# A change to a kernel

A Trainium2 kernel in raw Bass. Each change is traced through the code before it is run; then its result is given, and at the end why.

## The inputs

From the reference program:

~~~python
kernel_name = 'mk_dlrm_tower_d1_rec_r8_7f5029'
~~~

The reference program's inputs, by name, type and shape:

~~~text
dense_ctx: float32 [512, 16]
ids: int32 [512, 39]
tbl_0: float32 [125000, 32]
tbl_1: float32 [1000, 32]
tbl_2: float32 [1250, 32]
tbl_3: float32 [1000, 32]
tbl_4: float32 [1250, 32]
tbl_5: float32 [1250, 32]
tbl_6: float32 [12500, 32]
tbl_7: float32 [1250, 32]
tbl_8: float32 [1250, 32]
tbl_9: float32 [125000, 32]
tbl_10: float32 [1250, 32]
tbl_11: float32 [12500, 32]
tbl_12: float32 [1250, 32]
tbl_13: float32 [12500, 32]
tbl_14: float32 [12500, 32]
tbl_15: float32 [125000, 32]
tbl_16: float32 [1250, 32]
tbl_17: float32 [1000, 32]
tbl_18: float32 [125000, 32]
tbl_19: float32 [125000, 32]
tbl_20: float32 [1250, 32]
tbl_21: float32 [1250, 32]
tbl_22: float32 [12500, 32]
tbl_23: float32 [1250, 32]
tbl_24: float32 [1000, 32]
tbl_25: float32 [12500, 32]
tbl_26: float32 [1000, 32]
tbl_27: float32 [12500, 32]
tbl_28: float32 [1000, 32]
tbl_29: float32 [125000, 32]
tbl_30: float32 [1000, 32]
tbl_31: float32 [12500, 32]
tbl_32: float32 [1250, 32]
tbl_33: float32 [1250, 32]
tbl_34: float32 [1000, 32]
tbl_35: float32 [1250, 32]
tbl_36: float32 [12500, 32]
tbl_37: float32 [12500, 32]
tbl_38: float32 [1000, 32]
W_top1: float32 [757, 512]
b_top1: float32 [512]
W_top2: float32 [512, 256]
b_top2: float32 [256]
W_top3: float32 [256, 1]
L0_rec_w: float32 [32, 741, 32]
~~~

## The kernel

This version passes the check below.

~~~python
import concourse.bass as bass
from concourse import mybir
from contextlib import ExitStack
F = 39
D = 32
B = 512
P = 128
BT = B // P
Q = P // D
NBLK = (F + Q - 1) // Q
ROWS = [125000, 1000, 1250, 1000, 1250, 1250, 12500, 1250, 1250, 125000, 1250, 12500, 1250, 12500, 12500, 125000, 1250,
        1000, 125000, 125000, 1250, 1250, 12500, 1250, 1000, 12500, 1000, 12500, 1000, 125000, 1000, 12500, 1250, 1250,
        1000, 1250, 12500, 12500, 1000]
KH = 125
ORDER = sorted(range(F), key=lambda f: ROWS[f])[:Q]
ORDER += [f for f in range(F) if f not in ORDER]
J = max(ROWS[f] for f in ORDER[:Q]) // KH
NPAIR = F * (F - 1) // 2
DENSE = 16
H1, H2 = 512, 256
def pair_index(i, j):
    return i * F - i * (i + 1) // 2 + (j - i - 1)
def plan():
    chunks = []
    for f in range(F):
        n = f // Q
        cross = [(m, [(f, tuple(range(Q)))]) for m in range(n)]
        for m in range(0, n - 1, 2):
            chunks.append((f, cross[m:m + 2]))
        if n % 2:
            if f % 2:
                chunks.append((f, [(n - 1, [(f - 1, tuple(range(Q)))]), cross[n - 1]]))
            elif f == F - 1:
                chunks.append((f, [cross[n - 1], (n, [(Q * n + 1, (0,)), (Q * n + 2, (1,)), (Q * n, (2,))])]))
        if f % Q == Q - 1:
            a = Q * n
            chunks.append((f, [(n, [(a + 1, (0, 2, 3))]), (n, [(a + 2, (0,)), (a, (3,)), (a + 3, (2,))])]))
    return chunks
CHUNKS = plan()
TILES = [t for _, tiles in CHUNKS for t in tiles]
PARTS = [(m, f, qs) for m, parts in TILES for f, qs in parts]
NT, NW = len(TILES), len(PARTS)
FIRST_TILE = [sum(len(t) for _, t in CHUNKS[:k]) for k in range(len(CHUNKS) + 1)]
FIRST_PART = [sum(len(p) for _, t in CHUNKS[:k] for _, p in t) for k in range(len(CHUNKS) + 1)]
PIECE = 15
NPIECE = (NW + PIECE - 1) // PIECE
WC = PIECE * P // Q
ROWS_T = P // Q
KT = (NT + ROWS_T - 1) // ROWS_T
NBATCH = (NT + Q - 1) // Q
TBUF, WRING, EHL, NAT = 3, 3, 3, 3
PRODS = 5
NFIRST = 21
FLUSH = (2, 4, 5)
def z_row(t, q):
    return t // ROWS_T, D * (t % Q) + Q * ((t % ROWS_T) // Q) + q
def batch_of(t):
    return t // Q
def last_chunk_of(batch):
    last = min(Q * batch + Q, NT) - 1
    return next(k for k in range(len(CHUNKS)) if FIRST_TILE[k + 1] > last)
def steps():
    out = [("table",), ("onehot", 0), ("table low",), ("onehot", 1)]
    for j in range(J):
        if j + 2 < J:
            out.append(("onehot", j + 2))
        out.append(("slice", j))
        if j == 0:
            out.append(("consts",))
    out += [("weights", 0), ("picked",), ("weights", 1), ("hot low",)]
    piece = 2
    layer1 = [(done, (use, m)) for use, done in enumerate(FLUSH) for m in range(H1 // P)]
    next_layer1 = 0
    first_use = [next((k for k, c in enumerate(CHUNKS) if any(g == f for _, p in c[1] for g, _ in p)), len(CHUNKS))
                 for f in range(F)]
    need = [min(first_use[f:]) for f in range(F)]
    split, stack = Q, 0
    def stacked():
        nonlocal stack
        out.append(("feature", stack))
        stack += 1
        if stack > Q and (stack % Q == 0 or stack == F):
            out.append(("block", (stack - 1) // Q))
    for k in range(len(CHUNKS)):
        while split < F and need[split] <= k + AHEAD_SPLIT:
            if split - stack >= EHL - 1:
                stacked()
            else:
                out.append(("split", split))
                split += 1
        while stack < F and need[stack] <= k + AHEAD_STACK:
            stacked()
        if piece < NPIECE and k % W_CHUNKS == 0:
            out.append(("weights", piece))
            piece += 1
        out.append(("chunk", k))
        if layer1 and k >= max(last_chunk_of(layer1[0][0] * ROWS_T // Q - 1) + 5, next_layer1):
            out.append(("layer1", *layer1.pop(0)[1]))
            next_layer1 = k + LAYER1_GAP
    for _, unit in layer1:
        out.append(("layer1", *unit))
    return out
LAYER1_GAP = 3
TOP_AT = 30
W_CHUNKS = 2
WBUF = 2
AHEAD_SPLIT = 5
AHEAD_STACK = 3
STEPS = steps()
SPARE = [s for s in STEPS if s[0] in ("feature", "block", "layer1")]
USE = {s: n for n, s in enumerate(SPARE)}
EARLY = sum(s in USE for s in STEPS[:STEPS.index(("chunk", 0))])
def bank_of(n):
    return 0 if n >= EARLY else n % (1 + 2 * TBUF)
def use_before(n):
    return max((m for m in range(n) if bank_of(m) == bank_of(n)), default=None)
def tower(nc, dense_t, ids_t, tables, hot_ids, hot_rows, pick_c, w_dense, w1_z, w1_dense, b1_t, w2_t, b2_t, w3_t, ident_c, select_c, out):
    fp32 = mybir.dt.float32
    fp32r = mybir.dt.float32r
    bf16 = mybir.dt.bfloat16
    fp16 = mybir.dt.float16
    int32 = mybir.dt.int32
    ALU = mybir.AluOpType
    ACT = mybir.ActivationFunctionType
    w_split = nc.dram_tensor("w_split", (NPIECE, 2, P, WC), fp32, kind="Internal").ap()
    ctx = ExitStack()
    with ctx:
        def sb(name, shape, dt=fp32):
            return ctx.enter_context(nc.sbuf_tensor(name, shape, dt))
        def sem(name):
            return ctx.enter_context(nc.semaphore(name))
        ids = sb("ids_sb", [P, (F - Q) * BT], mybir.dt.int32)
        e_nat = sb("e_nat", [P, NAT, BT, Q, D])
        e_parts = sb("e_parts", [P, EHL, BT, 2, 2, D], fp32r)
        e_stack_first = sb("e_stack_first", [P, NFIRST, B], fp32r)
        e_blk = sb("e_blk", [P, NBLK, B])
        w_raw = sb("w_raw", [P, WBUF, WC])
        w_parts = sb("w_parts", [P, WBUF, 2, WC], fp32r)
        w_ring = sb("w_ring", [P, WRING, PIECE, P], fp32r)
        prod = sb("prod", [P, PRODS, 2, B])
        z = sb("z", [P, KT, B])
        w1 = sb("w1", [P, KT, H1])
        w1d = sb("w1d", [DENSE, H1])
        dense = sb("dense", [DENSE, B])
        w2 = sb("w2", [P, H1 // P, H2])
        w3 = sb("w3", [P, H2 // P])
        b1 = sb("b1", [P, H1 // P])
        b2 = sb("b2", [P, H2 // P])
        h1 = sb("h1", [P, H1 // P, B])
        h2 = prod[:, 0]
        y = prod[0:1, 1, 0, :]
        ident = sb("ident", [P, P])
        select = sb("select", [P, 2 * D - Q])
        ident_r = sb("ident_r", [P, P], fp32r)
        with ExitStack() as early:
            def early_sb(name, shape, dt):
                return early.enter_context(nc.sbuf_tensor(name, shape, dt))
            table = early_sb("table", [KH, Q, J, D], fp32)
            table_parts = early_sb("table_parts", [KH, 3, Q, J, D], bf16)
            hot_ids_16 = early_sb("hot_ids_16", [KH, Q * B], fp16)
            row_of = early_sb("row_of", [KH, J], fp32)
            pick_in = early_sb("pick_in", [P, 2, P], fp32)
            pick = early_sb("pick", [P, 2, P], fp32r)
            e_high_t = early_sb("e_high_t", [P, B], fp32r)
            e_low_t = early_sb("e_low_t", [P, B], fp32r)
        e_stack_late = sb("e_stack_late", [P, F - NFIRST, B], fp32r)
        hot_ids_in = h1[0:KH].rearrange("p a b -> p (a b)").bitcast(int32)
        onehot = z[0:KH].rearrange("p a b -> p (a b)").bitcast(bf16).rearrange("p (a b) -> p a b", a=KT // 2)
        def e_stack(f):
            return e_stack_first[:, f, :] if f < NFIRST else e_stack_late[:, f - NFIRST, :]
        t_ps = [ctx.enter_context(nc.psum_tensor(f"t_ps{i}", [P, 2, B], fp32)) for i in range(TBUF)]
        z_ps = ctx.enter_context(nc.psum_tensor("z_ps", [P, B], fp32))
        spare = ctx.enter_context(nc.psum_tensor("spare", [P, B], fp32))
        h1_ps = [t_ps[m // 2][:, m % 2, :] for m in range(H1 // P)]
        h2_ps = [t_ps[2][:, m, :] for m in range(H2 // P)]
        y_ps = z_ps[0:1, :]
        ids_in = sem("ids_in")
        row_of_in = sem("row_of_in")
        consts_in = sem("consts_in")
        top_in = sem("top_in")
        table_in = sem("table_in")
        hot_ids_arrived = sem("hot_ids_arrived")
        pick_ready = sem("pick_ready")
        table_high = sem("table_high")
        table_rest = sem("table_rest")
        table_mid = sem("table_mid")
        table_low = sem("table_low")
        hot_ids_ready = sem("hot_ids_ready")
        onehot_ready = sem("onehot_ready")
        onehot_used = sem("onehot_used")
        picked_out = sem("picked_out")
        hot_high = sem("hot_high")
        hot_low = sem("hot_low")
        gathered = [sem(f"gathered{f}") for f in range(F)]
        pad_zeroed = sem("pad_zeroed")
        e_high = sem("e_high")
        e_low = sem("e_low")
        spare_filled = sem("spare_filled")
        spare_out = sem("spare_out")
        w_raw_in = [sem(f"w_raw_in{i}") for i in range(WBUF)]
        w_high = sem("w_high")
        w_low = sem("w_low")
        w_saved = [sem(f"w_saved{i}") for i in range(WBUF)]
        w_loaded = [sem(f"w_loaded{i}") for i in range(WRING)]
        t_ready = sem("t_ready")
        prod_ready = sem("prod_ready")
        summed = sem("summed")
        z_out = sem("z_out")
        h1_sum = sem("h1_sum")
        h1_added = sem("h1_added")
        h1_ready = sem("h1_ready")
        h2_sum = sem("h2_sum")
        h2_ready = sem("h2_ready")
        y_sum = sem("y_sum")
        y_ready = sem("y_ready")
        y_stored = sem("y_stored")
        def bank(step):
            at = bank_of(USE[step]) - 1
            return spare[:] if at < 0 else t_ps[at // 2][:, at % 2, :]
        def rows_twice(f):
            rows = e_nat[:, f // Q % NAT, :, f % Q, :]
            return bass.AP(rows.tensor, rows.offset, [rows.ap[0], rows.ap[1], [0, 2], rows.ap[2]])
        block = ctx.enter_context(nc.Block())
        @block.gpsimd
        def _(pool):
            nc.gpsimd.memset(e_blk[P - D:P, NBLK - 1, :], 0.0).then_inc(pad_zeroed, 1)
            pool.wait_ge(ids_in, 16)
            def gather(f):
                if f % Q == 0 and f // Q > NAT:
                    pool.wait_ge(spare_filled, USE["block", f // Q - NAT] + 1)
                for bt in range(BT):
                    at = (f - Q) * BT + bt
                    pool.indirect_dma_start(
                        out=e_nat[:, f // Q % NAT, bt, f % Q, :], out_offset=None, in_=tables[ORDER[f]],
                        in_offset=bass.IndirectOffsetOnAxis(ap=ids[:, at:at + 1], axis=0),
                    ).then_inc(gathered[f], 16)
            for f in range(Q, F):
                gather(f)
        @block.sync
        def _(sp):
            def raw(i):
                sp.dma_start(w_raw[:, i % WBUF, :], w_dense[i]).then_inc(w_raw_in[i % WBUF], 16)
            def load(i):
                sp.wait_ge(w_saved[i % WBUF], 16 * (i // WBUF + 1))
                if i >= WRING:
                    last = PIECE * (i - WRING + 1)
                    sp.wait_ge(t_ready, next(k for k in range(len(CHUNKS)) if FIRST_PART[k + 1] >= last) + 1)
                for s in range(2):
                    piece = w_split[i, s]
                    twice = bass.AP(piece.tensor, piece.offset, [[0, 2], [Q * WC, D], [1, Q * WC]])
                    sp.dma_start(w_ring[2 * D * s:2 * D * (s + 1), i % WRING].bitcast(fp32).rearrange("p a b -> p (a b)"),
                                 twice).then_inc(w_loaded[i % WRING], 16)
            sp.dma_start(ids[:], ids_t).then_inc(ids_in, 16)
            for q in range(Q):
                sp.dma_start(table[:, q], tables[ORDER[q]].rearrange("(p j) x -> p j x", p=KH)).then_inc(table_in, 16)
            every = bass.AP(hot_ids.tensor, hot_ids.offset, [[0, KH], [1, Q * B]])
            sp.dma_start(hot_ids_in, every).then_inc(hot_ids_arrived, 16)
            sp.dma_start(row_of[:], hot_rows).then_inc(row_of_in, 16)
            sp.dma_start(pick_in[:], pick_c).then_inc(consts_in, 16)
            sp.dma_start(ident[:], ident_c).then_inc(consts_in, 16)
            sp.dma_start(select[:], select_c).then_inc(consts_in, 16)
            raw(0)
            raw(1)
            loaded = 0
            for step in STEPS:
                if step[0] == "weights":
                    i = step[1]
                    sp.wait_ge(w_high, i + 1)
                    sp.wait_ge(w_low, i + 1)
                    sp.dma_start(w_split[i].rearrange("s p x -> p s x"),
                                 w_parts[:, i % WBUF].bitcast(fp32)).then_inc(w_saved[i % WBUF], 16)
                    if i + WBUF < NPIECE:
                        raw(i + WBUF)
                    if loaded < min(i, WRING):
                        load(loaded)
                        loaded += 1
                elif step[0] == "chunk":
                    if WRING <= loaded < NPIECE and FIRST_PART[step[1]] >= PIECE * (loaded - WRING + 1):
                        load(loaded)
                        loaded += 1
                    if step[1] == TOP_AT:
                        sp.wait_ge(hot_ids_ready, 1)
                        for tile, source in ((w1, w1_z), (w1d, w1_dense), (dense, dense_t), (w2, w2_t), (w3, w3_t),
                                             (b1, b1_t), (b2, b2_t)):
                            sp.dma_start(tile[:], source).then_inc(top_in, 16)
            sp.wait_ge(y_ready, 1)
            sp.dma_start(out.rearrange("b o -> o b"), y).then_inc(y_stored, 16)
            sp.wait_ge(y_stored, 16)
        @block.scalar
        def _(act):
            z_taken = 0
            top_waited = False
            def take_z():
                nonlocal z_taken
                last = min(ROWS_T // Q * (z_taken + 1), NBATCH)
                act.wait_ge(summed, last)
                nc.scalar.copy(z[:, z_taken, :], z_ps[:]).then_inc(z_out, 1)
                z_taken += 1
            for step in STEPS:
                if step[0] == "weights":
                    i = step[1]
                    act.wait_ge(w_raw_in[i % WBUF], 16 * (i // WBUF + 1))
                    if i >= WBUF:
                        act.wait_ge(w_saved[i % WBUF], 16 * (i // WBUF))
                    nc.scalar.copy(w_parts[:, i % WBUF, 0, :], w_raw[:, i % WBUF, :]).then_inc(w_high, 1)
                elif step[0] == "split":
                    f = step[1]
                    act.wait_ge(gathered[f], 16 * BT)
                    if f - Q >= EHL:
                        act.wait_ge(spare_filled, USE["feature", f - EHL] + 1)
                    nc.scalar.copy(e_parts[:, f % EHL, :, :, 0, :], rows_twice(f)).then_inc(e_high, 1)
                elif step[0] == "feature":
                    f = step[1]
                    act.wait_ge(spare_filled, USE[step] + 1)
                    nc.scalar.copy(e_stack(f), bank(step)).then_inc(spare_out, 1)
                elif step[0] == "table":
                    act.wait_ge(table_in, 16 * Q)
                    nc.scalar.copy(table_parts[:, 0], table[:]).then_inc(table_high, 1)
                    act.wait_ge(table_rest, 1)
                    nc.scalar.copy(table_parts[:, 1], table[:]).then_inc(table_mid, 1)
                elif step[0] == "picked":
                    act.wait_ge(onehot_used, J)
                    nc.scalar.copy(e_blk[:, 0, :], z_ps[:]).then_inc(picked_out, 1)
                    nc.scalar.copy(e_high_t[:], z_ps[:]).then_inc(hot_high, 1)
                elif step[0] == "block":
                    n = step[1]
                    rows = min(F - Q * n, Q) * D
                    act.wait_ge(spare_filled, USE[step] + 1)
                    nc.scalar.copy(e_blk[0:rows, n, :], bank(step)[0:rows, :]).then_inc(spare_out, 1)
                elif step[0] == "layer1" and step[1] == 0:
                    m = step[2]
                    if not top_waited:
                        act.wait_ge(top_in, 16 * 7)
                        top_waited = True
                    act.wait_ge(spare_filled, USE[step] + 1)
                    nc.scalar.activation(h1[:, m, :], spare[:], ACT.Identity, bias=b1[:, m:m + 1]).then_inc(spare_out, 1)
                elif step[0] == "chunk":
                    if z_taken < KT - 1 and step[1] >= last_chunk_of(ROWS_T // Q * (z_taken + 1) - 1) + 3:
                        take_z()
            while z_taken < KT:
                take_z()
            for m in range(H1 // P):
                act.wait_ge(h1_added, m + 1)
                nc.scalar.activation(h1[:, m, :], h1[:, m, :], ACT.Relu).then_inc(h1_ready, 1)
            for m in range(H2 // P):
                act.wait_ge(h2_sum, m + 1)
                nc.scalar.activation(h2[:, m, :], h2_ps[m], ACT.Relu, bias=b2[:, m:m + 1]).then_inc(h2_ready, 1)
            act.wait_ge(y_sum, 1)
            nc.scalar.copy(y, y_ps).then_inc(y_ready, 1)
        @block.vector
        def _(dve):
            dve.wait_ge(pad_zeroed, 1)
            seen = set()
            for step in STEPS:
                if step[0] == "table":
                    dve.wait_ge(table_high, 1)
                    nc.vector.tensor_tensor(table[:], table[:], table_parts[:, 0], ALU.subtract).then_inc(table_rest, 1)
                    dve.wait_ge(hot_ids_arrived, 16)
                    nc.vector.tensor_copy(hot_ids_16[:], hot_ids_in).then_inc(hot_ids_ready, 1)
                    dve.wait_ge(row_of_in, 16)
                elif step[0] == "onehot":
                    j = step[1]
                    dve.wait_ge(hot_ids_ready, 1)
                    if j >= KT // 2:
                        dve.wait_ge(onehot_used, j - KT // 2 + 1)
                    nc.vector.tensor_scalar(onehot[:, j % (KT // 2), :], hot_ids_16[:], row_of[:, j:j + 1], None,
                                            ALU.is_equal).then_inc(onehot_ready, 1)
                elif step[0] == "table low":
                    dve.wait_ge(table_mid, 1)
                    nc.vector.tensor_tensor(table_parts[:, 2], table[:], table_parts[:, 1],
                                            ALU.subtract).then_inc(table_low, 1)
                elif step[0] == "consts":
                    dve.wait_ge(consts_in, 16 * 3)
                    nc.vector.tensor_copy(ident_r[:], ident[:])
                    nc.vector.tensor_copy(pick[:], pick_in[:]).then_inc(pick_ready, 1)
                elif step[0] == "hot low":
                    dve.wait_ge(hot_high, 1)
                    nc.vector.tensor_tensor(e_low_t[:], e_blk[:, 0, :], e_high_t[:].bitcast(fp32),
                                            ALU.subtract).then_inc(hot_low, 1)
                elif step[0] == "weights":
                    i = step[1]
                    dve.wait_ge(w_high, i + 1)
                    nc.vector.tensor_tensor(w_parts[:, i % WBUF, 1, :], w_raw[:, i % WBUF, :],
                                            w_parts[:, i % WBUF, 0, :].bitcast(fp32), ALU.subtract).then_inc(w_low, 1)
                elif step[0] == "split":
                    f = step[1]
                    dve.wait_ge(e_high, f - Q + 1)
                    nc.vector.tensor_tensor(e_parts[:, f % EHL, :, :, 1, :], rows_twice(f),
                                            e_parts[:, f % EHL, :, :, 0, :].bitcast(fp32), ALU.subtract).then_inc(e_low, 1)
                elif step[0] == "chunk":
                    k = step[1]
                    tiles = CHUNKS[k][1]
                    first, n = tiles[0][0], len(tiles)
                    by = e_blk[:, first:first + 2, :]
                    if tiles[-1][0] == first:
                        by = e_blk[:, first:first + 1, :].to_broadcast([P, n, B])
                    dve.wait_ge(t_ready, k + 1)
                    for m in sorted({m for m, _ in tiles} - seen):
                        if m == 0:
                            dve.wait_ge(picked_out, 1)
                        else:
                            dve.wait_ge(spare_out, USE["block", m] + 1)
                        seen.add(m)
                    if k >= PRODS:
                        dve.wait_ge(summed, batch_of(FIRST_TILE[k - PRODS + 1] - 1) + 1)
                    nc.vector.tensor_tensor(prod[:, k % PRODS, 0:n, :], t_ps[k % TBUF][:, 0:n, :], by,
                                            ALU.mult).then_inc(prod_ready, 1)
                elif step[0] == "layer1" and step[1] > 0:
                    m = step[2]
                    dve.wait_ge(spare_filled, USE[step] + 1)
                    nc.vector.tensor_tensor(h1[:, m, :], spare[:], h1[:, m, :], ALU.add).then_inc(spare_out, 1)
            for m in range(H1 // P):
                dve.wait_ge(h1_sum, m + 1)
                nc.vector.tensor_tensor(h1[:, m, :], h1_ps[m], h1[:, m, :], ALU.add).then_inc(h1_added, 1)
        @block.tensor
        def _(pe):
            batches = 0
            def sums(upto):
                nonlocal batches
                while batches < NBATCH and last_chunk_of(batches) < upto:
                    b = batches
                    pe.wait_ge(prod_ready, last_chunk_of(b) + 1)
                    per = ROWS_T // Q
                    if b == 0:
                        pe.wait_ge(hot_high, 1)
                    elif b % per == 0:
                        pe.wait_ge(z_out, b // per)
                    for t in range(Q * b, min(Q * b + Q, NT)):
                        k = next(k for k in range(len(CHUNKS)) if FIRST_TILE[k + 1] > t)
                        g, at = t % Q, Q * (b % per)
                        last = nc.tensor.matmul(z_ps[D * g:D * (g + 1), :], select[:, D - Q - at:2 * D - Q - at],
                                                prod[:, k % PRODS, t - FIRST_TILE[k], :],
                                                start=(b % per == 0), stop=(b % per == per - 1 or t + Q >= NT))
                    last.then_inc(summed, 1)
                    batches += 1
            def spare_free(step):
                if use_before(USE[step]) is not None:
                    pe.wait_ge(spare_out, use_before(USE[step]) + 1)
            stacks = 0
            top_waited = False
            for step in STEPS:
                if step[0] == "slice":
                    j = step[1]
                    if j == 0:
                        pe.wait_ge(table_low, 1)
                    pe.wait_ge(onehot_ready, j + 1)
                    for i in range(3):
                        for q in range(Q):
                            last = nc.tensor.matmul(z_ps[D * q:D * (q + 1), :], table_parts[:, i, q, j, :],
                                                    onehot[:, j % (KT // 2), q * B:(q + 1) * B],
                                                    start=(j == 0 and i == 0), stop=(j == J - 1 and i == 2))
                    last.then_inc(onehot_used, 1)
                elif step[0] == "feature" and step[1] < Q:
                    f = step[1]
                    if f == 0:
                        pe.wait_ge(pick_ready, 1)
                        pe.wait_ge(hot_low, 1)
                    spare_free(step)
                    rows = slice(D * (f % Q), D * (f % Q + 1))
                    nc.tensor.matmul(bank(step), pick[rows, 0, :], e_high_t[rows, :], start=True, stop=False)
                    nc.tensor.matmul(bank(step), pick[rows, 1, :], e_low_t[rows, :], start=False,
                                     stop=True).then_inc(spare_filled, 1)
                elif step[0] == "feature":
                    f = step[1]
                    pe.wait_ge(e_low, f - Q + 1)
                    spare_free(step)
                    for bt in range(BT):
                        parts = e_parts[:, f % EHL, bt].rearrange("p r s x -> p (r s x)")
                        last = nc.tensor.matmul(bank(step)[:, bt * P:(bt + 1) * P], parts, ident_r[:], start=True, stop=True)
                    last.then_inc(spare_filled, 1)
                elif step[0] == "block":
                    n = step[1]
                    fs = min(F - Q * n, Q)
                    spare_free(step)
                    for bt in range(BT):
                        last = nc.tensor.transpose(bank(step)[0:fs * D, bt * P:(bt + 1) * P],
                                                   e_nat[:, n % NAT, bt, 0:fs, :].rearrange("p f x -> p (f x)"), ident[:])
                    last.then_inc(spare_filled, 1)
                elif step[0] == "layer1":
                    use, m = step[1:]
                    cols = slice(m * P, (m + 1) * P)
                    if not top_waited:
                        pe.wait_ge(top_in, 16 * 7)
                        top_waited = True
                    spare_free(step)
                    pe.wait_ge(z_out, FLUSH[use])
                    kts = range(FLUSH[use - 1] if use else 0, FLUSH[use])
                    if use == 0:
                        nc.tensor.matmul(spare[:], w1d[:, cols], dense[:], start=True, stop=False)
                    for kt in kts:
                        last = nc.tensor.matmul(spare[:], w1[:, kt, cols], z[:, kt, :],
                                                start=(use > 0 and kt == kts[0]), stop=(kt == kts[-1]))
                    last.then_inc(spare_filled, 1)
                elif step[0] == "chunk":
                    k = step[1]
                    sums(k - TBUF + 1)
                    if k >= TBUF:
                        pe.wait_ge(prod_ready, k - TBUF + 1)
                    else:
                        uses = [n for n in range(EARLY) if bank_of(n) in (1 + 2 * k, 2 + 2 * k)]
                        if uses:
                            pe.wait_ge(spare_out, uses[-1] + 1)
                    part = FIRST_PART[k]
                    for n, (m, parts) in enumerate(CHUNKS[k][1]):
                        for at, (f, qs) in enumerate(parts):
                            i = part // PIECE
                            if part % PIECE == 0:
                                pe.wait_ge(w_loaded[i % WRING], 32 * (i // WRING + 1))
                            if USE["feature", f] + 1 > stacks:
                                stacks = USE["feature", f] + 1
                                pe.wait_ge(spare_out, stacks)
                            last = nc.tensor.matmul(t_ps[k % TBUF][:, n, :], w_ring[:, i % WRING, part % PIECE, :],
                                                    e_stack(f), start=(at == 0), stop=(at == len(parts) - 1))
                            part += 1
                    last.then_inc(t_ready, 1)
            sums(len(CHUNKS))
            pe.wait_ge(z_out, KT)
            for m in range(H1 // P):
                for kt in range(FLUSH[-1], KT):
                    last = nc.tensor.matmul(h1_ps[m], w1[:, kt, m * P:(m + 1) * P], z[:, kt, :],
                                            start=(kt == FLUSH[-1]), stop=(kt == KT - 1))
                last.then_inc(h1_sum, 1)
            for kt in range(H1 // P):
                pe.wait_ge(h1_ready, kt + 1)
                for m in range(H2 // P):
                    last = nc.tensor.matmul(h2_ps[m], w2[:, kt, m * P:(m + 1) * P], h1[:, kt, :],
                                            start=(kt == 0), stop=(kt == H1 // P - 1))
                    if kt == H1 // P - 1:
                        last.then_inc(h2_sum, 1)
            for m in range(H2 // P):
                pe.wait_ge(h2_ready, m + 1)
                last = nc.tensor.matmul(y_ps, w3[:, m:m + 1], h2[:, m, :], start=(m == 0), stop=(m == H2 // P - 1))
            last.then_inc(y_sum, 1)
def lay_out(inputs):
    import numpy as np
    def array(name):
        return np.ascontiguousarray(inputs[name])
    arrays = {f"tbl_{f}": array(f"tbl_{f}") for f in range(F)}
    ids = array("ids")[:, ORDER]
    arrays["hot_ids"] = np.ascontiguousarray(ids.T[:Q].reshape(1, Q * B))
    arrays["ids"] = np.ascontiguousarray(ids.reshape(BT, P, F).transpose(1, 2, 0)[:, Q:].reshape(P, -1))
    arrays["dense"] = np.ascontiguousarray(array("dense_ctx").T)
    w = array("L0_rec_w")
    parts = np.zeros((D, NPIECE * PIECE, Q, D), w.dtype)
    for n, (m, f, qs) in enumerate(PARTS):
        for q in qs:
            a, b = ORDER[f], ORDER[Q * m + q]
            parts[:, n, q, :] = w[:, pair_index(b, a), :] if b < a else w[:, pair_index(a, b), :].T
    arrays["w"] = np.ascontiguousarray(parts.reshape(D, NPIECE, Q * WC).transpose(1, 0, 2).reshape(NPIECE, P, WC))
    w1 = array("W_top1")
    w1_z = np.zeros((P, KT, H1), w1.dtype)
    for t, (m, parts_) in enumerate(TILES):
        kt = z_row(t, 0)[0]
        for f, qs in parts_:
            for q in qs:
                a, b = ORDER[f], ORDER[Q * m + q]
                w1_z[z_row(t, q)[1], kt] = w1[pair_index(min(a, b), max(a, b))]
    arrays["w1_z"] = w1_z
    arrays["w1_dense"] = np.ascontiguousarray(w1[NPAIR:])
    arrays["b1"] = np.ascontiguousarray(array("b_top1").reshape(H1 // P, P).T)
    arrays["w2"] = np.ascontiguousarray(array("W_top2").reshape(H1 // P, P, H2).transpose(1, 0, 2))
    arrays["b2"] = np.ascontiguousarray(array("b_top2").reshape(H2 // P, P).T)
    arrays["w3"] = np.ascontiguousarray(array("W_top3").reshape(H2 // P, P).T)
    arrays["ident"] = np.eye(P, dtype=np.float32)
    select = np.zeros((P, 2 * D - Q), np.float32)
    for q in range(Q):
        select[D * q:D * (q + 1), D - Q + q] = 1.0
    arrays["select"] = select
    arrays["hot_rows"] = np.arange(KH * J, dtype=np.float32).reshape(KH, J)
    pick = np.zeros((Q, D, 2, 2, 2, D), np.float32)
    for s in range(2):
        for x in range(D):
            pick[:, x, s, :, s, x] = 1.0
    arrays["pick"] = pick.reshape(P, 2, P)
    return arrays
def kernel(**inputs):
    import concourse.bacc as _bacc
    from concourse import mybir as _mybir
    from concourse.bass_utils import run_bass_kernel_spmd as _run
    nc = _bacc.Bacc("TRN2", target_bir_lowering=False, num_devices=1)
    arrays = {f"in_{name}": a for name, a in lay_out(inputs).items()}
    aps = {name: nc.dram_tensor(name, a.shape, _mybir.dt.from_np(a.dtype), kind="ExternalInput").ap()
           for name, a in arrays.items()}
    out = nc.dram_tensor("out_y", (B, 1), _mybir.dt.float32, kind="ExternalOutput").ap()
    tower(nc, aps["in_dense"], aps["in_ids"], [aps[f"in_tbl_{f}"] for f in range(F)],
          aps["in_hot_ids"], aps["in_hot_rows"], aps["in_pick"], aps["in_w"], aps["in_w1_z"],
          aps["in_w1_dense"], aps["in_b1"], aps["in_w2"], aps["in_b2"], aps["in_w3"], aps["in_ident"],
          aps["in_select"], out)
    r = _run(nc, [arrays], core_ids=[0])
    return r.results[0]["out_y"]
~~~

## The check

Each version is built for the chip and then run in the instruction-level simulator with its race detector on. The run must end, and the outputs must be finite and agree with the reference within bounds. A version can fail by a data race, a semaphore race, a deadlock, NaN or inf, wrong values, a read of memory that it has not written, or a refusal by the build. The simulator fills memory that was never written with NaN and refuses most reads of bytes that still belong to an earlier tile. The race detector takes semaphore waits and drains, with what follows from them, as order. Queue order serves between TensorE's matmuls and transposes, except in the row-tile case below; on another engine it does not order a compute instruction's write after an earlier compute instruction's read, whatever the distance. It also counts as data races, when nothing orders them, two engines on one PSUM bank and 32-partition quadrant, reads included; two matmuls from different row tiles of one tiling mode into one bank and quadrant; and two Pool instructions in which different Q7 cores both read or both write the same 16 partitions, the cores being counted from each operand's start partition. A wait on an engine's compute instruction covers its earlier compute instructions. Most reads of SBUF or PSUM bytes last written under another tensor's name are refused, padding included.

## Change 1, to the kernel above

~~~diff
--- before.py
+++ after.py
@@ -100,7 +100,7 @@
     for _, unit in layer1:
         out.append(("layer1", *unit))
     return out
-LAYER1_GAP = 3
+LAYER1_GAP = 7
 TOP_AT = 30
 W_CHUNKS = 2
 WBUF = 2
~~~

### Trace

1. There is one hunk: `LAYER1_GAP = 3` becomes 7. It feeds `next_layer1 = k + LAYER1_GAP` in `steps()`. It moves the twelve "layer1" steps, and with them the `USE` numbers, and so the waits on `spare_filled` and `spare_out`. The data concerned include PSUM `spare`, `h1`, `z` and `w1`. No shape or allocation changes.

2. Sizes. Group n below 9 gives 2n+1 chunks, 81 in all for n = 0..8. Group 9 (f = 36..38) gives 3·4 + 2 = 14. So there are 95 chunks, 0..94, of two tiles each. NT = 190, KT = 6, NBATCH = 48, and `last_chunk_of(b)` is 2b+1 up to the last batch, which ends at chunk 94.

3. Placement. `FLUSH` 2, 4, 5 give batches 15, 31, 39, last chunks 31, 63, 79, so the thresholds are 36, 68, 84. With gap 3 the units follow chunks 36, 39, 42, 45; 68, 71, 74, 77; 84, 87, 90, 93. With gap 7 they follow 36, 43, 50, 57; then 68, 75, 82, 89; then `next_layer1` is 96, beyond 94. The four units of use 2 are emitted by `for _, unit in layer1: out.append(...)`, after chunk 94.

4. Could the later units lack their `z`? Unit (2,m) has `pe.wait_ge(z_out, FLUSH[use])`, that is 5. ACT takes the fifth at chunk 82 (79 + 3), on `summed` 40. At chunk 82 PE runs `sums(80)`, which includes batch 39 since 79 < 80. So it closes. For use 1, z_out 4 is taken at chunk 66, before 68. For use 0, z_out 2 is taken at 34, before 36.

5. Does the tail deadlock? At (2,1) PE waits for `spare_out` of (2,0), which DVE gives after chunk 94. DVE at chunk 94 needs `summed` for batch 44 (`FIRST_TILE[90] - 1` = 179), value 45. PE's `sums(92)` at chunk 94 has issued batches through 45 (last chunk 91). DVE therefore advances, the four units run, and then PE reaches `sums(len(CHUNKS))`. ACT meanwhile stands in its last `take_z`, and no use 0 unit is left for it. No cycle.

6. Is the bank `spare` safe? Late uses all have `bank_of` = 0, so `spare_free` waits for the previous use's evacuation. ACT and DVE increments of `spare_out` are therefore serial. The same chain orders ACT's write of `h1[:, m]` in use 0 before DVE's use 1, and use 1 before use 2.

7. What orders the last units before the final additions? The tail has `dve.wait_ge(h1_sum, m + 1)` and then `tensor_tensor(h1[:, m, :], h1_ps[m], h1[:, m, :], ALU.add)`. It reads and rewrites what unit (2,m) read and wrote on the same engine. With gap 3, (2,3) preceded chunk 94 on DVE, and PE's `prod_ready` wait for batch 47, value 95, covered it before `h1_sum`. That cover came only from its position.

8. Now `prod_ready` 95 comes from an instruction before all four units. For m = 0, 1, 2, PE's `spare_free` for (2,1), (2,2), (2,3) waits for `spare_out` of (2,0), (2,1), (2,2), then PE increments `h1_sum`; those close. For m = 3, nothing waits on the `spare_out` of (2,3): `spare_free` looks only at the use before, and no later use exists.

9. Could another path cover (2,3)? PE's `pe.wait_ge(z_out, KT)` leads to ACT's copy and to `summed`, which need only chunk 94. ACT's `act.wait_ge(h1_added, m + 1)` does cover DVE's earlier work, but PE's four `h1_sum` increments are issued before its first `h1_ready` wait, and DVE waits on nothing from ACT there. So the wait for `h1_sum` 4 carries no completion of (2,3).

10. Does the DVE queue serve instead? The check says that queue order on an engine other than TensorE does not order a write after an earlier read, whatever the distance. Unit (2,3) reads `h1[:, 3, :]`; the final m = 3 addition writes it. The Trainium skill's VectorE page also warns that the drain between operations does not make a same-engine read-after-write safe. The three additions between them are no semaphore wait on (2,3). The pair is unordered.

11. Remaining places: `h1_ps[m]` in `t_ps` is rewritten only after `prod_ready` 95, and the use 2 units touch `spare`, another bank. Feature and block steps keep their places, only their numbers shift, and `USE` supplies both sides.

12. Forecast: no deadlock and no early value fault was found. The one fault is certain by dependence: unit (2,3) and the final addition to `h1[:, 3, :]` on VectorE have no semaphore between them. A data race should be reported.

Verdict before the run: it fails with a data race (chance of passing: 5 in 100).

### Result

The version failed with a data race.

~~~text
RaceCondition: Single-core race (core 0)
READ(h1) without proper synchronization with prior op WRITE(h1) which is DVE instruction #166, but this READ is only synchronized with DVE instructions through #165.
Prior Instruction I-1333 : DVE TensorTensor wait:S[spare_filled]>=60 out=[dt.float32@h1_set+1536:[[2048, 128], [1, 512]]] in=[dt.float32@spare_set:[[512, 128], [1, 512]], dt.float32@h1_set+1536:[[2048, 128], [1, 512]]] op=AluOpType.add  update:S[spare_out]++1
Current Instruction I-1341 : DVE TensorTensor wait:S[h1_sum]>=4 out=[dt.float32@h1_set+1536:[[2048, 128], [1, 512]]] in=[dt.float32@t_ps1_set+512:[[1024, 128], [1, 512]], dt.float32@h1_set+1536:[[2048, 128], [1, 512]]] op=AluOpType.add  update:S[h1_added]++1
~~~

## Trying a fix

Steps 7 to 10 found it: I-1333 is unit (2,3), `spare_filled` 60, DVE #166; I-1341 is the final addition at `h1_sum` 4, synchronized only through #165. A repair can make VectorE wait for `spare_out` of that last unit, `len(SPARE)` = 60, before the final additions.

~~~diff
--- before.py
+++ after.py
@@ -410,4 +410,5 @@
                     dve.wait_ge(spare_filled, USE[step] + 1)
                     nc.vector.tensor_tensor(h1[:, m, :], spare[:], h1[:, m, :], ALU.add).then_inc(spare_out, 1)
+            dve.wait_ge(spare_out, len(SPARE))
             for m in range(H1 // P):
                 dve.wait_ge(h1_sum, m + 1)
~~~

Each SPARE step increments `spare_out` once, so the full count includes the completion of unit (2,3) and no increment is left uncounted. All sixty come from work before this wait, and none needs `h1_added`, so no deadlock is expected. The four final additions touch different columns of `h1`. The remaining risk is a later race that the stopped run did not reach; the `h1_ready`, `h2_sum` and `y_sum` chain looks unchanged by the gap. Chance of passing: 94 in 100.

The patched version passed the check.

The run confirms that the wait for `spare_out` 60 orders unit (2,3) before the final addition, without a deadlock or a second fault; the patched version was not run on a chip. It cures the fault and keeps the gap of 7. The additions for m = 0, 1, 2 now also wait for (2,3), which they do not need. By the code, PE could instead wait for 60 before its final `h1_ps` matmuls.

## Why change 1 failed

The deciding rule is the check's: semaphore waits and drains order, DVE queue order does not.

`LAYER1_GAP = 3` puts the last use's m = 3 unit after chunk 93 and before chunk 94. `prod_ready` 95 then covers it, and `h1_sum` carries that to DVE: a real chain that still depends on placement.

On a chip, likely only the checker objects: the VectorE page measured that one intervening DVE operation removes such stale reads, and here three additions intervene. The page still gives AWS's compiler as requiring a semaphore. Not run.

The trace in hindsight. The forecast of a data race was right. Step 8 decided it: "nothing waits on the `spare_out` of (2,3)"; steps 7 and 9, on the lost cover and the absence of another path, hold too. Step 1 overstates in saying that the twelve units move: by the lists of step 3, (0,0) stays after chunk 36 and (1,0) after chunk 68, so ten move. Step 10 names the earlier read and later write; the run reports the earlier write and later read of the same two instructions. The patched version, which adds only a DVE wait before the final additions, passed; that agrees with step 5, which found no cycle in the tail.

To carry over. When a scheduling constant moves steps past the last loop item, check whether a later access on the same engine, TensorE apart, that conflicts with what they read or write was ordered only by a semaphore that the last item increments.
